# A change to a kernel

A Trainium2 kernel in raw Bass. Each change is traced through the code before it is run; then its result is given, and at the end why.

## The inputs

From the reference program:

~~~python
kernel_name = 'mk_seq_postln_d1_jaxref_r4_c0add1'
_drawn_inputs = setup_inputs
def setup_inputs(seed: int=0):
    np.random.seed(seed)
    _w = jnp.asarray
    def _L0_attn_setup():
        import jax, jax.numpy as jnp
        import numpy as np
        HIDDEN = 256
        STATE = 16
        BATCH = 4
        SEQ = 1024
        LN_EPS = 1e-05
        key = jax.random.key(seed)
        k_x, k_a, k_b, k_c, k_d = jax.random.split(key, 5)
        x = jax.random.normal(k_x, (BATCH, SEQ, HIDDEN), dtype=jnp.float32)
        A = jax.random.normal(k_a, (STATE, STATE), dtype=jnp.float32) * 0.1
        B = jax.random.normal(k_b, (STATE, HIDDEN), dtype=jnp.float32) * 0.1
        C = jax.random.normal(k_c, (HIDDEN, STATE), dtype=jnp.float32) * 0.1
        D = jax.random.normal(k_d, (HIDDEN, HIDDEN), dtype=jnp.float32) * 0.1
        gamma = jnp.ones((HIDDEN,), dtype=jnp.float32)
        beta = jnp.zeros((HIDDEN,), dtype=jnp.float32)
        return {'x': x, 'A': A, 'B': B, 'C': C, 'D': D, 'gamma': gamma, 'beta': beta}
    _L0_attn_in = _L0_attn_setup()
    def _L0_ffn_setup():
        import jax, jax.numpy as jnp
        import numpy as np
        BLOCK = 16
        _GRID = jnp.array([0.0, 0.5, 1.0, 1.5, 2.0, 3.0, 4.0, 6.0], dtype=jnp.float32)
        _MID = jnp.array([0.25, 0.75, 1.25, 1.75, 2.5, 3.5, 5.0], dtype=jnp.float32)
        def fp4_quant_dequant(x):
            shape = x.shape
            xb = x.reshape(shape[:-1] + (shape[-1] // BLOCK, BLOCK))
            scale = jnp.max(jnp.abs(xb), axis=-1, keepdims=True) / 6.0
            scale = jnp.maximum(scale, jnp.float32(1e-12))
            xn = xb / scale
            idx = jnp.searchsorted(_MID, jnp.abs(xn))
            q = _GRID[idx] * jnp.sign(xn) * scale
            return q.reshape(shape)
        def fp4_linear(x, w):
            xq = fp4_quant_dequant(x)
            wq = fp4_quant_dequant(w)
            return jnp.einsum('bsk,nk->bsn', xq, wq)
        key = jax.random.key(seed)
        k1, k2, k3, k4 = jax.random.split(key, 4)
        H, I = (256, 704)
        x = jax.random.normal(k1, (4, 1024, H), dtype=jnp.float32)
        w_gate = jax.random.normal(k2, (I, H), dtype=jnp.float32) * 0.02
        w_up = jax.random.normal(k3, (I, H), dtype=jnp.float32) * 0.02
        w_down = jax.random.normal(k4, (H, I), dtype=jnp.float32) * 0.02
        return {'x': x, 'w_gate': w_gate, 'w_up': w_up, 'w_down': w_down}
    _L0_ffn_in = _L0_ffn_setup()
    _d = {'L0_attn_x': _L0_attn_in['x'], 'L0_attn_A': _L0_attn_in['A'], 'L0_attn_B': _L0_attn_in['B'], 'L0_attn_C': _L0_attn_in['C'], 'L0_attn_D': _L0_attn_in['D'], 'L0_attn_gamma': _L0_attn_in['gamma'], 'L0_attn_beta': _L0_attn_in['beta'], 'L0_ffn_w_gate': _L0_ffn_in['w_gate'], 'L0_ffn_w_up': _L0_ffn_in['w_up'], 'L0_ffn_w_down': _L0_ffn_in['w_down']}
    _x0 = _d['L0_attn_x']
    _d['L0_attn_x'] = jax.random.normal(jax.random.fold_in(jax.random.key(seed), 1), (4, 2048, 256), dtype=_x0.dtype)
    del _x0
    return _d
def setup_inputs(seed=0):
    import zlib
    import numpy as np
    out = dict(_drawn_inputs(seed))
    spreads = {'L0_attn_gamma': (1.0, 0.2), 'L0_attn_beta': (0.0, 0.1)}
    factors = {}
    for name, (base, spread) in spreads.items():
        noise = np.random.default_rng([zlib.crc32(name.encode()), seed]).standard_normal(out[name].shape)
        drawn = base * np.exp(spread * noise) if base else spread * noise
        out[name] = jnp.asarray(drawn.astype(out[name].dtype))
    for name, factor in factors.items():
        out[name] = (out[name] * factor).astype(out[name].dtype)
    return out
~~~

## The kernel

This version passes the check below. Parts that the changes do not touch are left out, as marked.

~~~python
from contextlib import ExitStack
import concourse.bass as bass
from concourse import mybir
F32 = mybir.dt.float32
F32R = mybir.dt.float32r
ALU = mybir.AluOpType
ACT = mybir.ActivationFunctionType
# ... lines 8 to 13 stand in the diff
LEAST = 1.25 * MAGIC
MIN_SCALE = 1e-12
SIXTH = 1.0 / 6.0
SIXTH_UP = (1.0 + 2.0 ** -22) / 6.0
def ssm_fp4_ffn(nc, x, A, B, C, D, gamma, beta, w_gate, w_up, w_down, out):
    BATCH, SEQ, H = x.shape
    N = A.shape[0]
    FF = w_gate.shape[0]
    KH = H // P
    HALVES = BATCH * SEQ // (P * CHUNK)
# ... lines 24 to 30 stand in the diff
    FB = FF // BLOCK
    FH = FF // 2
    GU = 2 * FF
# ... lines 34 to 46 stand in the diff
            return ctx.enter_context(nc.sbuf_tensor(name, shape, dt))
        def bank(name):
            return ctx.enter_context(nc.psum_tensor(name, [P, 512], F32))
        def sem(name):
            return ctx.enter_context(nc.semaphore(name))
        ident = sb("ident", [P, P])
        neg_half = sb("neg_half", [P, 1])
        eps = sb("eps", [P, 1])
# ... lines 55 to 77 stand in the diff
        xRaw = scratch[:, 2 * W_COLS:].rearrange("p (b k) -> p b k", b=2)
        wAm = sb("wAm", [P, 3, W_COLS // BLOCK])
        used = [0]
        def view(width):
            at = used[0]
            used[0] += width
            assert used[0] <= 2 * W_COLS + 2 * CHUNK * H
            return scratch[:, at:at + width]
        hx = view(2 * FF).rearrange("p (b k) -> p b k", b=2)
        hm = view(2 * FF).rearrange("p (b k) -> p b k", b=2)
        silu = view(2 * FF).rearrange("p (b k) -> p b k", b=2)
# ... lines 89 to 91 left out
        x1p = view(RING * H).rearrange("p (b k) -> p b k", b=RING)
        xb = view(RING * H).rearrange("p (b k) -> p b k", b=RING)
        junk = view(H)
        xtHi = sb("xtHi", [P, 2, KH, P], F32R)
        xtLo = sb("xtLo", [P, 2, KH, P], F32R)
# ... lines 97 to 103 stand in the diff
        sum2 = sb("sum2", [P, CHUNK]); nm2t = sb("nm2t", [P, CHUNK]); ss2 = sb("ss2", [P, CHUNK])
        ve2t = sb("ve2t", [P, CHUNK]); rs2 = sb("rs2", [P, CHUNK])
        sum3 = sb("sum3", [P, CHUNK]); nm3t = sb("nm3t", [P, CHUNK]); ss3 = sb("ss3", [P, CHUNK])
        ve3t = sb("ve3t", [P, CHUNK]); rs3 = sb("rs3", [P, CHUNK])
        xAm = sb("xAm", [P, 4, HB]); xSc = sb("xSc", [P, 4, HB]); xRc = sb("xRc", [P, 4, HB])
        hAm = sb("hAm", [P, 4, FB]); hSc = sb("hSc", [P, 4, FB]); hRc = sb("hRc", [P, 4, FB])
        gate = [bank("gate0"), bank("gate1")]
        up = [bank("up0"), bank("up1")]
        yo = bank("yo")
        tx = bank("tx")
# ... lines 114 to 127 stand in the diff
        s_ldx = [sem(f"s_ldx{r}") for r in range(RING)]
        s_st = [sem(f"s_st{r}") for r in range(RING)]
        s_y = sem("s_y"); s_sq1 = sem("s_sq1"); s_ve1 = sem("s_ve1"); s_pow1 = sem("s_pow1")
        s_u = sem("s_u"); s_xb = sem("s_xb"); s_x1p = sem("s_x1p")
        s_nm2 = sem("s_nm2"); s_sq2 = sem("s_sq2"); s_ve2 = sem("s_ve2"); s_pow2 = sem("s_pow2")
        s_x1 = sem("s_x1"); s_amx = sem("s_amx"); s_xnx = sem("s_xnx"); s_mx = sem("s_mx")
        s_gx = sem("s_gx"); s_qx = sem("s_qx"); s_tx = sem("s_tx"); s_xhi = sem("s_xhi"); s_xlo = sem("s_xlo")
        s_gate = [sem("s_gate0"), sem("s_gate1")]; s_up = [sem("s_up0"), sem("s_up1")]
        s_silu = [sem("s_silu0"), sem("s_silu1")]; s_h = [sem("s_h0"), sem("s_h1")]
        s_amh = sem("s_amh"); s_xnh = sem("s_xnh"); s_mh = sem("s_mh"); s_gh = sem("s_gh"); s_qh = sem("s_qh")
        s_ta = sem("s_ta"); s_tb = sem("s_tb"); s_hia = sem("s_hia"); s_hib = sem("s_hib")
        s_loa = sem("s_loa"); s_lob = sem("s_lob"); s_dn = sem("s_dn")
        s_r = sem("s_r"); s_nm3 = sem("s_nm3"); s_sq3 = sem("s_sq3"); s_ve3 = sem("s_ve3")
        s_pow3 = sem("s_pow3"); s_out = sem("s_out")
        s_xam = sem("s_xam"); s_xsc = sem("s_xsc"); s_xsum = sem("s_xsum")
        s_ham = sem("s_ham"); s_hsc = sem("s_hsc"); s_hsum = sem("s_hsum")
        s_dve = sem("s_dve")
        s_act = sem("s_act")
# ... lines 146 to 153 left out
        def run(eng, ops):
# ... lines 155 to 162 left out
            with eng.Fori(PEELED, HALVES) as h:
                for i in range(CHUNK):
                    step(h, i, True)
            for i in range(last):
                step(HALVES, i, False)
        def done(h, m):
            return h * CHUNK + (m + 1)
        def done_dma(h, m):
            return h * (16 * CHUNK // RING) + 16 * (m // RING + 1)
        def w_target(g, low):
            _, what, k, n = W_GROUPS[g]
            src = wbanks[g % 3]
            if what == "gu":
                dst = (wguLo if low else wguHi)[:, :, k * P:(k + n) * P].rearrange("p c (r k) -> p r c k", k=P)
                return dst, src[:, 0:n * KH * P].rearrange("p (r c k) -> p r c k", r=n, c=KH)
            w = wdLo if low else wdHi
            if what == "dA":
                return w[:, 0:KDA, k * P:(k + 1) * P], src[:, :].rearrange("p (c k) -> p c k", k=P)
# ... lines 181 to 186 stand in the diff
            with nc.allow_non_contiguous_dma("small operands"):
                sp.dma_start(aRaw[:, :], A).then_inc(s_small, 16)
                sp.dma_start(bRaw[:, :], B).then_inc(s_small, 16)
                sp.dma_start(cRaw[:, :, :], C.rearrange("(k p) n -> p k n", p=P)).then_inc(s_small, 16)
                sp.dma_start(dRaw[:, :, :], D.rearrange("(k p) d -> p k d", p=P)).then_inc(s_small, 16)
            def load_x(h):
                if h >= 2:
# ... lines 194 to 220 stand in the diff
                j, r = m % CHUNK, m % RING
                tile = h * CHUNK + m
                hh = h + m // CHUNK
                if not isinstance(tile, int) or tile >= RING:
                    sp.wait_ge(s_y, done(h, m - RING))
# ... lines 226 to 232 stand in the diff
                sp.wait_ge(s_out, done(h, m))
                sp.dma_start(out_v[h + m // CHUNK, :, j, :], outTile[:, r, :]).then_inc(s_st[r], 16)
            run(sp, [(load, 0), (store, 6 + RING - 1)])
            for r in range(RING):
                sp.wait_ge(s_st[r], 16 * TILES // RING)
# ... lines 238 to 251 stand in the diff
                pool.wait_ge(s_wam, k + 1)
                nc.gpsimd.tensor_tensor(blocks(wX[:, at:at + n]), blocks(wX[:, at:at + n]),
                                        each_block(wAm[:, 0, b0:b0 + nb], nb), ALU.mult).then_inc(s_wxn, 1)
            def w_scale(k):
                at, n = W_PIECES[k]
# ... lines 257 to 260 left out
            for k in range(len(W_PIECES) + 1):
                if k < len(W_PIECES):
# ... lines 263 to 265 left out
            pool.wait_ge(s_bcast, 32)
            pool.wait_ge(s_wlo, len(W_GROUPS))
            def add_beta(h, m):
                r = m % RING
                pool.wait_ge(s_ldx[r], done_dma(h, m))
                nc.gpsimd.tensor_tensor(xb[:, r, :], xTile[:, r, :], beta_b[:, :], ALU.add).then_inc(s_xb, 1)
            def rstd(src, dst, ready, signal):
                def op(h, m):
                    j = m % CHUNK
                    pool.wait_ge(ready, done(h, m))
                    nc.gpsimd.tensor_tensor(dst[:, j:j + 1], src[:, j:j + 1], neg_half[:, :], ALU.pow).then_inc(signal, 1)
# ... lines 277 to 294 left out
            pow2 = rstd(ve2t, rs2, s_ve2, s_pow2)
            pow3 = rstd(ve3t, rs3, s_ve3, s_pow3)
            run(pool, [(h_norm, 4), (add_beta, 0), (pow1, 0), (x_norm, 1), (h_scale, 4), (x_scale, 1),
# ... lines 298 to 319 stand in the diff
            def xt_copy(u):
                h, t = u // 4, 2 * (u % 4)
                act.wait_ge(s_xt, u + 1)
                src = [yo, up[1]][u % 2][:, :].rearrange("p (t c k) -> p t c k", t=2, c=KH)
                nc.scalar.copy(xT[:, t:t + 2, :, h * P:(h + 1) * P], src).then_inc(s_xtc, 1)
            def w_abs(k):
                at, n = W_PIECES[k]
                act.wait_ge(s_wxn, k + 1)
                nc.scalar.activation(wM[:, at:at + n], wX[:, at:at + n], ACT.Abs, scale=MAGIC).then_inc(s_wm, 1)
            def w_hi(g):
# ... lines 330 to 347 stand in the diff
                act.wait_ge(s_y, done(h, m))
                nc.scalar.activation(junk, yo[:, 0:H], ACT.Square, scale=1.0 / 16.0,
                                     accum_out=ms1[:, j:j + 1]).then_inc(s_sq1, 1)
            def plus_eps(src, dst, scale, ready, signal):
                def op(h, m):
                    j = m % CHUNK
                    act.wait_ge(ready, done(h, m))
                    nc.scalar.activation(dst[:, j:j + 1], src[:, j:j + 1], ACT.Identity, bias=eps[:, :],
                                         scale=scale).then_inc(signal, 1)
                return op
            def neg_mean(src, dst, ready, signal):
                def op(h, m):
                    j = m % CHUNK
                    act.wait_ge(ready, done(h, m))
                    nc.scalar.mul(dst[:, j:j + 1], src[:, j:j + 1], -1.0 / H).then_inc(signal, 1)
                return op
            def spread(buf, ring, mean, dst, ready, signal):
                def op(h, m):
                    j = m % CHUNK
                    act.wait_ge(ready, done(h, m))
                    nc.scalar.activation(junk, buf[:, m % ring, :], ACT.Square, bias=mean[:, j:j + 1],
                                         accum_out=dst[:, j:j + 1]).then_inc(signal, 1)
# ... lines 370 to 373 left out
            def x_hi(h, m):
                act.wait_ge(s_tx, done(h, m))
                nc.scalar.copy(xtHi[:, m % 2, :, :].rearrange("p c k -> p (c k)"), tx[:, 0:H]).then_inc(s_xhi, 1)
# ... lines 377 to 385 left out
            def h_hi_a(h, m):
                act.wait_ge(s_ta, done(h, m))
                nc.scalar.copy(htHi[:, m % 2, 0:KDA, :].rearrange("p c k -> p (c k)"), ta[:, :]).then_inc(s_hia, 1)
            def h_hi_b(h, m):
                act.wait_ge(s_tb, done(h, m))
                nc.scalar.copy(htHi[0:96, m % 2, KDA:, :].rearrange("p c k -> p (c k)"),
                               tb[0:96, 0:2 * P]).then_inc(s_hib, 1)
# ... lines 393 to 403 left out
        def _(dve):
            def own(ins):
                dve_own[0] += 1
                ins.then_inc(s_dve, 1)
                dve.wait_ge(s_dve, dve_own[0])
            dve.wait_ge(s_dT, 1)
            own(nc.vector.tensor_reduce(csum[:, 0:KH], tx[:, :].rearrange("p (c k) -> p c k", c=KH), AX_X, ALU.add))
            own(nc.vector.tensor_scalar(csum[:, KH:2 * KH], csum[:, 0:KH], -1.0 / H, None, ALU.mult))
            for c in range(KH):
                ins = nc.vector.tensor_scalar(dT[:, c, :], tx[:, c * H:(c + 1) * H], csum[:, KH + c:KH + c + 1],
                                              None, ALU.add)
            ins.then_inc(s_dDone, 1)
# ... lines 416 to 426 stand in the diff
                nc.vector.reciprocal(am, up_).then_inc(s_wam, 1)
            def w_round(k):
                at, n = W_PIECES[k]
                wx, wm = wX[:, at:at + n], wM[:, at:at + n]
                dve.wait_ge(s_wm, k + 1)
                own(nc.vector.scalar_tensor_tensor(out=wx, in0=wm, scalar=LEAST, in1=wx, op0=ALU.max, op1=ALU.add))
                nc.vector.scalar_tensor_tensor(out=wm, in0=wm, scalar=LEAST, in1=wx, op0=ALU.max,
                                               op1=ALU.subtract, reverse1=True).then_inc(s_wg, 1)
            def w_lo(g):
                dve.wait_ge(s_whi, g + 1)
# ... lines 437 to 455 stand in the diff
                if k >= 1:
# ... lines 457 to 471 stand in the diff
                dve.wait_ge(s_pow1, done(h, m))
                nc.vector.scalar_tensor_tensor(out=x1p[:, r, :], in0=yo[:, 0:H], scalar=rs1[:, j:j + 1],
                                               in1=gamma_b[:, :], op0=ALU.mult, op1=ALU.mult).then_inc(s_u, 1)
            def add_x(h, m):
                j, r = m % CHUNK, m % RING
                dve.wait_ge(s_xb, done(h, m))
                dve.wait_ge(s_u, done(h, m))
                nc.vector.scalar_tensor_tensor(out=x1p[:, r, :], in0=x1p[:, r, :], scalar=1.0, in1=xb[:, r, :],
                                               op0=ALU.mult, op1=ALU.add,
                                               accum_out=sum2[:, j:j + 1]).then_inc(s_x1p, 1)
            def norm2(h, m):
                j, r = m % CHUNK, m % RING
                dve.wait_ge(s_pow2, done(h, m))
                nc.vector.tensor_scalar(x1[:, j, :], x1p[:, r, :], nm2t[:, j:j + 1], rs2[:, j:j + 1],
                                        ALU.add, ALU.mult).then_inc(s_x1, 1)
# ... lines 487 to 496 left out
            def x_round(h, m):
                v, mg = xq[:, m % 2, :], xm[:, m % 2, :]
                dve.wait_ge(s_mx, done(h, m))
                nc.vector.scalar_tensor_tensor(out=v, in0=mg, scalar=LEAST, in1=v, op0=ALU.max,
                                               op1=ALU.add).then_inc(s_xsum, 1)
                dve.wait_ge(s_xsum, done(h, m))
                nc.vector.scalar_tensor_tensor(out=mg, in0=mg, scalar=LEAST, in1=v, op0=ALU.max,
                                               op1=ALU.subtract, reverse1=True).then_inc(s_gx, 1)
            def x_lo(h, m):
                dve.wait_ge(s_xhi, done(h, m))
                nc.vector.tensor_tensor(xtLo[:, m % 2, :, :].rearrange("p c k -> p (c k)"), tx[:, 0:H],
                                        as_f32(xtHi[:, m % 2, :, :]).rearrange("p c k -> p (c k)"),
                                        ALU.subtract).then_inc(s_xlo, 1)
            def times_up(a):
                def op(h, m):
                    cols = slice(a * FH, (a + 1) * FH)
# ... lines 513 to 528 left out
            def h_round(h, m):
                v, mg = hx[:, m % 2, :], hm[:, m % 2, :]
                dve.wait_ge(s_mh, done(h, m))
                nc.vector.scalar_tensor_tensor(out=v, in0=mg, scalar=LEAST, in1=v, op0=ALU.max,
                                               op1=ALU.add).then_inc(s_hsum, 1)
                dve.wait_ge(s_hsum, done(h, m))
                nc.vector.scalar_tensor_tensor(out=mg, in0=mg, scalar=LEAST, in1=v, op0=ALU.max,
                                               op1=ALU.subtract, reverse1=True).then_inc(s_gh, 1)
            def h_lo_a(h, m):
                dve.wait_ge(s_hia, done(h, m))
                nc.vector.tensor_tensor(htLo[:, m % 2, 0:KDA, :].rearrange("p c k -> p (c k)"), ta[:, :],
                                        as_f32(htHi[:, m % 2, 0:KDA, :]).rearrange("p c k -> p (c k)"),
                                        ALU.subtract).then_inc(s_loa, 1)
            def h_lo_b(h, m):
                dve.wait_ge(s_hib, done(h, m))
                nc.vector.tensor_tensor(htLo[0:96, m % 2, KDA:, :].rearrange("p c k -> p (c k)"), tb[0:96, 0:2 * P],
                                        as_f32(htHi[0:96, m % 2, KDA:, :]).rearrange("p c k -> p (c k)"),
                                        ALU.subtract).then_inc(s_lob, 1)
# ... lines 547 to 552 left out
            def norm3(h, m):
# ... lines 554 to 556 left out
                if not isinstance(tile, int) or tile >= RING:
                    dve.wait_ge(s_st[r], done_dma(h, m - RING))
                nc.vector.tensor_scalar(outTile[:, r, :], x1[:, j, :], nm3t[:, j:j + 1], rs3[:, j:j + 1],
                                        ALU.add, ALU.mult).then_inc(s_out, 1)
# ... lines 561 to 564 left out
        def _(pe):
            pe.wait_ge(s_small, 64)
            pe.wait_ge(s_const, 2)
            for c in range(KH):
                for k in range(KH):
                    ins = nc.tensor.transpose(tx[:, c * H + k * P:c * H + (k + 1) * P],
                                              dRaw[:, k, c * P:(c + 1) * P], ident[:, :])
            ins.then_inc(s_dT, 1)
            for k in range(KH):
                ins = nc.tensor.transpose(ta[0:N, k * P:(k + 1) * P], cRaw[:, k, :], ident[:, :])
            ins.then_inc(s_dT, 1)
            def pw(e):
# ... lines 577 to 596 stand in the diff
                                 start=True, stop=True).then_inc(s_g, 1)
            def x_transposes(u):
                h, t = u // 4, 2 * (u % 4)
                if t == 0:
                    pe.wait_ge(s_xload[h % 2], 16 * (h // 2 + 1))
                if u >= 2:
                    pe.wait_ge(s_xtc, u - 1)
                to = [yo, up[1]][u % 2]
                for q in range(2 * KH):
                    ins = nc.tensor.transpose(to[:, q * P:(q + 1) * P],
                                              xRaw[:, h % 2, (t * KH + q) * P:(t * KH + q + 1) * P], ident[:, :])
                ins.then_inc(s_xt, 1)
            def w_transposes(g):
                piece, what, k, n = W_GROUPS[g]
                pe.wait_ge(s_wq, piece + 1)
                if g >= 3:
                    pe.wait_ge(s_wlo, g - 2)
                to = wbanks[g % 3]
                if what == "gu":
                    for q in range(n * KH):
                        at = k * H + q * P
                        ins = nc.tensor.transpose(to[:, q * P:(q + 1) * P], wM[:, at:at + P], ident[:, :])
                else:
                    for q, (row, rows) in enumerate(KD[:KDA] if what == "dA" else KD[KDA:]):
# ... lines 621 to 675 stand in the diff
                if not isinstance(tile, int) or tile >= 1:
                    pe.wait_ge(s_xlo, done(h, m - 1))
                for c in range(KH):
                    ins = nc.tensor.transpose(tx[:, c * P:(c + 1) * P], xm[:, m % 2, c * P:(c + 1) * P], ident[:, :])
                ins.then_inc(s_tx, 1)
            def ffn_up(banks, weights_at, ready, signal, a):
                def op(h, m):
                    tile = h * CHUNK + m
                    cols = slice(weights_at + a * FH, weights_at + (a + 1) * FH)
# ... lines 685 to 687 left out
                    split_products(banks[a][:, 0:FH],
                                   [((xtHi[:, m % 2, c, :], xtLo[:, m % 2, c, :]),
                                     (wguHi[:, c, cols], wguLo[:, c, cols])) for c in range(KH)]).then_inc(signal[a], 1)
                return op
            def h_turn_a(h, m):
# ... lines 693 to 696 left out
                for q, (row, rows) in enumerate(KD[:KDA]):
                    ins = nc.tensor.transpose(ta[0:rows, q * P:(q + 1) * P], hm[:, m % 2, row:row + rows], ident[:, :])
                ins.then_inc(s_ta, 1)
            def h_turn_b(h, m):
# ... lines 701 to 704 left out
                for q, (row, rows) in enumerate(KD[KDA:]):
                    ins = nc.tensor.transpose(tb[0:rows, q * P:(q + 1) * P], hm[:, m % 2, row:row + rows], ident[:, :])
                ins.then_inc(s_tb, 1)
# ... lines 708 to 737 left out
    for i, (shape, dtype) in enumerate(_OUTS):
# ... lines 739 to 744 left out
~~~

## The check

Each version is built for the chip and then run in the instruction-level simulator with its race detector on. The run must end, and the outputs must be finite and agree with the reference within bounds. A version can fail by a data race, a semaphore race, a deadlock, NaN or inf, wrong values, a read of memory that it has not written, or a refusal by the build. The simulator fills memory that was never written with NaN and refuses most reads of bytes that still belong to an earlier tile. The race detector takes semaphore waits and drains, with what follows from them, as order. Queue order serves between TensorE's matmuls and transposes, except in the row-tile case below; on another engine it does not order a compute instruction's write after an earlier compute instruction's read, whatever the distance. It also counts as data races, when nothing orders them, two engines on one PSUM bank and 32-partition quadrant, reads included; two matmuls from different row tiles of one tiling mode into one bank and quadrant; and two Pool instructions in which different Q7 cores both read or both write the same 16 partitions, the cores being counted from each operand's start partition. A wait on an engine's compute instruction covers its earlier compute instructions. Most reads of SBUF or PSUM bytes last written under another tensor's name are refused, padding included.

## Change 1, to the kernel above

~~~diff
--- before.py
+++ after.py
@@ -8,6 +8,7 @@
 AX_X = mybir.AxisListType.X
 P = 128
 CHUNK = 8
+SUPER = 8
 BLOCK = 16
 LN_EPS = 1e-5
 MAGIC = float(2 ** 22)
@@ -24,7 +25,12 @@
     TILES = HALVES * CHUNK
     CHUNKS = BATCH * SEQ // CHUNK
     CPB = SEQ // CHUNK
-    ROUNDS = CPB.bit_length() - 1
+    SPB = CPB // SUPER
+    SUPERS = BATCH * SPB
+    ROUNDS = SPB.bit_length() - 1
+    LOG_C = CHUNK.bit_length() - 1
+    LOG_S = SUPER.bit_length() - 1
+    SQUARES = LOG_C + LOG_S + ROUNDS
     PAIRS = CHUNKS // 512
     BPP = BATCH // PAIRS
     HB = H // BLOCK
@@ -34,13 +40,17 @@
     KD = [(0, 128), (128, 128), (256, 128), (384, 128), (512, 96), (608, 96)]
     KDA = 4
     NKD = len(KD)
-    assert CHUNK * N == P and H == 2 * P and FF == 704 and PAIRS == 2 and 2 * GU // P == 22
+    assert CHUNK * N == P and SUPER == CHUNK and SUPERS == P and H == 2 * P and FF == 704 and PAIRS == 2 and 2 * GU // P == 22
     WG_ROWS = GU // P
     W_COLS = WG_ROWS * H + KH * FF
     W_PIECES = [(0, 3 * H), (3 * H, 3 * H), (6 * H, 3 * H), (9 * H, 2 * H),
                 (WG_ROWS * H, FF), (WG_ROWS * H + FF, FF)]
     W_GROUPS = [(0, "gu", 0, 2), (1, "gu", 2, 2), (1, "gu", 4, 2), (2, "gu", 6, 2), (2, "gu", 8, 1),
                 (3, "gu", 9, 2), (4, "dA", 0, 0), (4, "dB", 0, 0), (5, "dA", 1, 0), (5, "dB", 1, 0)]
+    STATES_AFTER = {4 * KH * b + 4 * KH + 1: b for b in range(BATCH - 1)}
+    GROUPS_FROM = max(STATES_AFTER)
+    LAST_AFTER = {u + 2: b for u, b in STATES_AFTER.items()}
+    ABS_AFTER = {9: (0, 1, 2), 13: (3,), 17: (4, 5)}
     RING = 4
     with ExitStack() as ctx:
         def sb(name, shape, dt=F32):
@@ -55,23 +65,27 @@
         gamma_b = sb("gamma_b", [P, H])
         beta_b = sb("beta_b", [P, H])
         dT = sb("dT", [P, KH, H])
-        cPad = sb("cPad", [P, CHUNK, H])
+        cStack = sb("cStack", [3 * N, H], F32R)
         wguHi = sb("wguHi", [P, KH, GU], F32R)
         wguLo = sb("wguLo", [P, KH, GU], F32R)
         wdHi = sb("wdHi", [P, NKD, H], F32R)
         wdLo = sb("wdLo", [P, NKD, H], F32R)
         xT = sb("xT", [P, CHUNK, KH, CHUNKS])
-        states = sb("states", [P, CHUNKS])
+        statesHi = sb("statesHi", [P, CHUNKS], F32R)
+        statesLo = sb("statesLo", [P, CHUNKS], F32R)
         dRaw = sb("dRaw", [P, KH, H])
         cRaw = sb("cRaw", [P, KH, N])
         aRaw = sb("aRaw", [N, N])
         bRaw = sb("bRaw", [N, H])
-        cT = sb("cT", [N, H])
         csum = sb("csum", [P, 4])
-        power = sb("power", [N, 2 * (3 + ROUNDS), N])
+        power = sb("power", [N, 2 * SQUARES, N])
         qRev = sb("qRev", [N, CHUNK + 1, N])
         gPad = sb("gPad", [P, KH, 2 * P - N])
-        carry = sb("carry", [N, BATCH, CPB + 1])
+        sRev = sb("sRev", [N, 2 * SUPER, N])
+        fLast = sb("fLast", [N, CHUNKS])
+        eLast = sb("eLast", [N, SUPERS])
+        carry = sb("carry", [N, BATCH, SPB + 1])
+        enter = sb("enter", [P, SUPERS])
         scratch = sb("scratch", [P, 2 * W_COLS + 2 * CHUNK * H])
         wX = scratch[:, 0:W_COLS]
         wM = scratch[:, W_COLS:2 * W_COLS]
@@ -97,7 +111,10 @@
         htHi = sb("htHi", [P, 2, NKD, P], F32R)
         htLo = sb("htLo", [P, 2, NKD, P], F32R)
         xtTile = sb("xtTile", [P, RING, KH, P])
-        stTile = sb("stTile", [P, RING, P])
+        stTile = sb("stTile", [3 * N, RING, P], F32R)
+        qPad = xtTile[:, :, :, :].rearrange("p b c k -> p (b c) k")
+        cHi = xtHi[0:N, 0, :, :].rearrange("p c k -> p (c k)")
+        cLo = xtLo[0:N, 0, :, :].rearrange("p c k -> p (c k)")
         xTile = view(RING * H).rearrange("p (b k) -> p b k", b=RING)
         outTile = view(RING * H).rearrange("p (b k) -> p b k", b=RING)
         ms1 = sb("ms1", [P, CHUNK]); ve1t = sb("ve1t", [P, CHUNK]); rs1 = sb("rs1", [P, CHUNK])
@@ -114,14 +131,16 @@
         ta = bank("ta")
         tb = bank("tb")
         wbanks = [ta, tb, tx]
-        s_small = sem("s_small"); s_bcast = sem("s_bcast"); s_wload = sem("s_wload")
+        s_small = sem("s_small"); s_bcast = sem("s_bcast")
+        s_wload = [sem(f"s_wload{q}") for q in range(4)]
         s_xload = [sem("s_xload0"), sem("s_xload1")]
-        s_const = sem("s_const"); s_cpad0 = sem("s_cpad0"); s_cpad = sem("s_cpad")
-        s_dT = sem("s_dT"); s_dSum = sem("s_dSum"); s_dDone = sem("s_dDone")
+        s_const = sem("s_const"); s_qpad0 = sem("s_qpad0"); s_qpad = sem("s_qpad"); s_cstack = sem("s_cstack")
+        s_dT = sem("s_dT"); s_dDone = sem("s_dDone")
         s_pw = sem("s_pw"); s_pwc = sem("s_pwc"); s_g = sem("s_g"); s_gc = sem("s_gc")
         s_xt = sem("s_xt"); s_xtc = sem("s_xtc")
-        s_loc = sem("s_loc"); s_locc = sem("s_locc"); s_rnd = sem("s_rnd"); s_rndc = sem("s_rndc")
-        s_in = sem("s_in"); s_states = sem("s_states")
+        s_loc = sem("s_loc"); s_last = sem("s_last"); s_ent0 = sem("s_ent0"); s_elast = sem("s_elast")
+        s_rnd = sem("s_rnd"); s_rndc = sem("s_rndc"); s_ent = sem("s_ent"); s_entc = sem("s_entc")
+        s_st_ps = sem("s_st_ps"); s_sthi = sem("s_sthi"); s_states = sem("s_states")
         s_wam = sem("s_wam"); s_wxn = sem("s_wxn"); s_wm = sem("s_wm"); s_wg = sem("s_wg")
         s_wq = sem("s_wq"); s_wt = sem("s_wt"); s_whi = sem("s_whi"); s_wlo = sem("s_wlo")
         s_ld = [sem(f"s_ld{r}") for r in range(RING)]
@@ -181,6 +200,10 @@
             return w[0:96, KDA:, k * P:(k + 1) * P], src[0:96, 0:2 * P].rearrange("p (c k) -> p c k", k=P)
         def as_f32(ap):
             return ap.bitcast(F32)
+        def last_chunks(c):
+            return fLast[:, :].rearrange("p (b s c) -> p b s c", b=BATCH, c=SUPER)[:, :, :, c]
+        def to_sup(ap):
+            return ap.rearrange("p (b s) -> p b s", b=BATCH)
         block = ctx.enter_context(nc.Block())
         @block.sync
         def _(sp):
@@ -194,27 +217,38 @@
                     sp.wait_ge(s_xt, 4 * (h - 1))
                 sp.dma_start(xRaw[:, h % 2, :], x_v[h].rearrange("p t d -> p (t d)")).then_inc(s_xload[h % 2], 16)
             load_x(0)
+            load_x(1)
             wg = wX[:, 0:WG_ROWS * H].rearrange("p (r k) -> p r k", k=H)
             full = FF // P
             part = FF - full * P
-            sp.dma_start(wg[:, 0:full, :], w_gate[0:full * P, :].rearrange("(r p) k -> p r k", p=P)).then_inc(s_wload, 16)
-            sp.dma_start(wg[0:part, full, :], w_gate[full * P:FF, :]).then_inc(s_wload, 16)
-            sp.dma_start(wg[part:P, full, :], w_up[0:P - part, :]).then_inc(s_wload, 16)
-            load_x(1)
+            rows3 = W_PIECES[0][1] // H
+            def gate_rows(a, b):
+                return w_gate[a * P:b * P, :].rearrange("(r p) k -> p r k", p=P)
+            sp.dma_start(wg[:, 0:rows3, :], gate_rows(0, rows3)).then_inc(s_wload[0], 16)
+            sp.dma_start(wg[:, rows3:full, :], gate_rows(rows3, full)).then_inc(s_wload[1], 16)
+            sp.dma_start(wg[0:part, full, :], w_gate[full * P:FF, :]).then_inc(s_wload[1], 16)
+            sp.dma_start(wg[part:P, full, :], w_up[0:P - part, :]).then_inc(s_wload[1], 16)
+            load_x(2)
             sp.dma_start(wg[:, full + 1:WG_ROWS, :],
-                         w_up[P - part:FF, :].rearrange("(r p) k -> p r k", p=P)).then_inc(s_wload, 16)
+                         w_up[P - part:FF, :].rearrange("(r p) k -> p r k", p=P)).then_inc(s_wload[2], 16)
+            load_x(3)
             sp.dma_start(wX[:, WG_ROWS * H:].rearrange("p (r k) -> p r k", k=FF),
-                         w_down.rearrange("(r p) k -> p r k", p=P)).then_inc(s_wload, 16)
+                         w_down.rearrange("(r p) k -> p r k", p=P)).then_inc(s_wload[3], 16)
             sp.dma_start(gamma_b[:, :], gamma.unsqueeze(0).to_broadcast([P, H])).then_inc(s_bcast, 16)
             sp.dma_start(beta_b[:, :], beta.unsqueeze(0).to_broadcast([P, H])).then_inc(s_bcast, 16)
-            sp.wait_ge(s_cpad0, 1)
             sp.wait_ge(s_dDone, 2)
-            for t in range(CHUNK):
-                r = CHUNK - 1 - t
-                sp.dma_start(cPad[N * r:N * r + N, t, :], cT[:, :]).then_inc(s_cpad, 16)
-            for h in range(2, HALVES):
+            for q, part_ in enumerate((cHi, cLo, cHi)):
+                sp.dma_start(cStack[N * q:N * q + N, :], part_).then_inc(s_cstack, 16)
+            sp.wait_ge(s_qpad0, 1)
+            sp.wait_ge(s_gc, KH)
+            for c in range(SUPER):
+                r = SUPER - 1 - c
+                sp.dma_start(qPad[N * r:N * r + N, c, :],
+                             qRev[:, 0:CHUNK, :].rearrange("p a n -> p (a n)")).then_inc(s_qpad, 16)
+            for h in range(4, HALVES):
                 load_x(h)
             sp.wait_ge(s_states, PAIRS)
+            sp.wait_ge(s_sthi, PAIRS)
             sp.wait_ge(s_xtc, 4 * HALVES)
             sp.wait_ge(s_wlo, len(W_GROUPS))
             def load(h, m):
@@ -226,7 +260,9 @@
                     sp.wait_ge(s_xb, done(h, m - RING))
                 cols = bass.ds(hh * P, P)
                 sp.dma_start(xtTile[:, r, :, :], xT[:, j, :, cols]).then_inc(s_ld[r], 16)
-                sp.dma_start(stTile[:, r, :], states[:, cols]).then_inc(s_ld[r], 16)
+                rows = slice(N * (CHUNK - 1 - j), N * (CHUNK - j))
+                for q, part_ in enumerate((statesHi, statesHi, statesLo)):
+                    sp.dma_start(stTile[N * q:N * q + N, r, :], part_[rows, cols]).then_inc(s_ld[r], 16)
                 sp.dma_start(xTile[:, r, :], x_v[hh, :, j, :]).then_inc(s_ldx[r], 16)
             def store(h, m):
                 j, r = m % CHUNK, m % RING
@@ -238,14 +274,15 @@
         @block.gpsimd
         def _(pool):
             nc.gpsimd.memset(ident[:, :], 0.0).then_inc(s_const, 1)
-            nc.gpsimd.memset(cPad[:, :, :], 0.0).then_inc(s_cpad0, 1)
             nc.gpsimd.memset(neg_half[:, :], -0.5)
             nc.gpsimd.memset(eps[:, :], LN_EPS)
             nc.gpsimd.memset(gPad[:, :, P:], 0.0)
             nc.gpsimd.memset(carry[:, :, 0:1], 0.0)
+            nc.gpsimd.memset(sRev[:, SUPER + 1:, :], 0.0)
             pool.wait_ge(s_const, 1)
             nc.gpsimd.affine_select(out=ident[:, :], in_=ident[:, :], compare_op=ALU.not_equal, fill=1.0,
                                     base=0, pattern=[[-1, P]], channel_multiplier=1).then_inc(s_const, 1)
+            nc.gpsimd.memset(qPad, 0.0).then_inc(s_qpad0, 1)
             def w_norm(k):
                 at, n = W_PIECES[k]
                 b0, nb = at // BLOCK, n // BLOCK
@@ -298,22 +335,28 @@
                        (pow2, 0), (pow3, 6)])
         @block.scalar
         def _(act):
-            def power_copy(k, dst, cols, signal=s_pwc):
+            def power_copy(k, dst, cols):
                 act.wait_ge(s_pw, k)
-                nc.scalar.copy(dst, yo[0:N, cols[0]:cols[1]].rearrange("p (a n) -> p a n", n=N)).then_inc(signal, 1)
+                nc.scalar.copy(dst, up[0][0:N, cols[0]:cols[1]].rearrange("p (a n) -> p a n", n=N)).then_inc(s_pwc, 1)
+            def powers(e):
+                if e == 0:
+                    power_copy(1, power[:, 1:2, :], (0, N))
+                    power_copy(1, qRev[:, CHUNK - 1:CHUNK, :], (0, N))
+                    return
+                power_copy(e + 1, power[:, 2 * e:2 * e + 2, :], (0, 2 * N))
+                if e == LOG_C:
+                    power_copy(e + 1, sRev[:, SUPER - 1:SUPER, :], (N, 2 * N))
+                if e <= LOG_C + LOG_S:
+                    rev, e0 = (qRev, e) if e <= LOG_C else (sRev, e - LOG_C)
+                    n_new = 2 ** (e0 - 1)
+                    power_copy(e + 1, rev[:, CHUNK - 2 ** e0:CHUNK - n_new, :], (2 * N, (2 + n_new) * N))
             act.wait_ge(s_small, 64)
             act.wait_ge(s_const, 2)
             nc.scalar.copy(power[:, 0, :], aRaw[:, :]).then_inc(s_pwc, 1)
             nc.scalar.copy(qRev[:, CHUNK, :], ident[0:N, 0:N]).then_inc(s_pwc, 1)
-            power_copy(1, power[:, 1:2, :], (0, N))
-            nc.scalar.copy(qRev[:, 7:8, :], yo[0:N, 0:N].rearrange("p (a n) -> p a n", n=N)).then_inc(s_pwc, 1)
-            for e in range(1, 4):
-                n_new = 2 ** (e - 1)
-                power_copy(e + 1, power[:, 2 * e:2 * e + 2, :], (0, 2 * N))
-                j0 = CHUNK - 2 ** e
-                power_copy(e + 1, qRev[:, j0:j0 + n_new, :], (2 * N, (2 + n_new) * N))
-            for e in range(4, 3 + ROUNDS):
-                power_copy(e + 1, power[:, 2 * e:2 * e + 2, :], (0, 2 * N))
+            nc.scalar.copy(sRev[:, SUPER, :], ident[0:N, 0:N]).then_inc(s_pwc, 1)
+            for e in range(LOG_C + 1):
+                powers(e)
             for c in range(KH):
                 act.wait_ge(s_g, c + 1)
                 nc.scalar.copy(gPad[:, c, 0:P], gate[c][:, 0:P]).then_inc(s_gc, 1)
@@ -330,18 +373,28 @@
                 act.wait_ge(s_wt, g + 1)
                 dst, src = w_target(g, 0)
                 nc.scalar.copy(dst, src).then_inc(s_whi, 1)
-            wk, wg_ = 0, 0
+            def last_states(b):
+                act.wait_ge(s_loc, b + 1)
+                cols = slice(b % BPP * CPB, (b % BPP + 1) * CPB)
+                nc.scalar.copy(fLast[:, b * CPB:(b + 1) * CPB], gate[b // BPP][0:N, cols]).then_inc(s_last, 1)
             for u in range(4 * HALVES):
                 xt_copy(u)
-                if u % 3 == 2 and wk < len(W_PIECES):
-                    w_abs(wk)
-                    wk += 1
-            while wk < len(W_PIECES):
-                w_abs(wk)
-                wk += 1
-            while wg_ < len(W_GROUPS):
-                w_hi(wg_)
-                wg_ += 1
+                if LOG_C + 1 + u < SQUARES:
+                    powers(LOG_C + 1 + u)
+                for k in ABS_AFTER.get(u, ()):
+                    w_abs(k)
+                if u in LAST_AFTER:
+                    last_states(LAST_AFTER[u])
+                if u >= GROUPS_FROM:
+                    w_hi(u - GROUPS_FROM)
+            for g in range(4 * HALVES - GROUPS_FROM, len(W_GROUPS)):
+                w_hi(g)
+            last_states(BATCH - 1)
+            act.wait_ge(s_ent0, 1)
+            nc.scalar.copy(eLast[:, :], up[0][0:N, 0:SUPERS]).then_inc(s_elast, 1)
+            for p in range(PAIRS):
+                act.wait_ge(s_st_ps, p + 1)
+                nc.scalar.copy(statesHi[:, p * 512:(p + 1) * 512], gate[p][:, :]).then_inc(s_sthi, 1)
             act.wait_ge(s_wlo, len(W_GROUPS))
             def mean_square(h, m):
                 j = m % CHUNK
@@ -416,11 +469,16 @@
             dve.wait_ge(s_dT, 2)
             own(nc.vector.tensor_reduce(csum[0:N, 0:1], ta[0:N, 0:H], AX_X, ALU.add))
             own(nc.vector.tensor_scalar(csum[0:N, 1:2], csum[0:N, 0:1], -1.0 / H, None, ALU.mult))
-            nc.vector.tensor_scalar(cT[:, :], ta[0:N, 0:H], csum[0:N, 1:2], None, ALU.add).then_inc(s_dDone, 1)
+            own(nc.vector.tensor_scalar(cHi, ta[0:N, 0:H], csum[0:N, 1:2], None, ALU.add))
+            nc.vector.scalar_tensor_tensor(out=cLo, in0=ta[0:N, 0:H], scalar=csum[0:N, 1:2], in1=as_f32(cHi),
+                                           op0=ALU.add, op1=ALU.subtract).then_inc(s_dDone, 1)
             def w_scales(k):
                 at, n = W_PIECES[k]
                 b0, nb = at // BLOCK, n // BLOCK
                 am, sc, up_ = (wAm[:, q, b0:b0 + nb] for q in range(3))
+                for q, (first, count) in enumerate(((0, 1), (1, 3), (2, 1), (4, 1))):
+                    if k == first:
+                        dve.wait_ge(s_wload[q], 16 * count)
                 own(nc.vector.tensor_reduce(am, blocks(wX[:, at:at + n]), AX_X, ALU.max, apply_absolute_value=True))
                 nc.vector.tensor_scalar(sc, am, SIXTH, MIN_SCALE, ALU.mult, ALU.max)
                 own(nc.vector.tensor_scalar(up_, am, SIXTH_UP, MIN_SCALE, ALU.mult, ALU.max))
@@ -437,19 +495,17 @@
                 hi, _ = w_target(g, 0)
                 dst, src = w_target(g, 1)
                 nc.vector.tensor_tensor(dst, src, as_f32(hi), ALU.subtract).then_inc(s_wlo, 1)
-            def local(p):
-                dve.wait_ge(s_loc, p + 1)
-                nc.vector.tensor_copy(states[:, p * 512:(p + 1) * 512], gate[p][:, :])
-                nc.vector.tensor_copy(carry[:, p * BPP:(p + 1) * BPP, 1:],
-                                      gate[p][0:N, :].rearrange("p (b c) -> p b c", b=BPP)).then_inc(s_locc, 1)
-            def doubling(k, p):
+            def add_within():
+                dve.wait_ge(s_rnd, 1)
+                dve.wait_ge(s_last, BATCH)
+                nc.vector.tensor_tensor(carry[:, :, 1:], to_sup(up[0][0:N, P:2 * P]), last_chunks(SUPER - 1),
+                                        ALU.add).then_inc(s_rndc, 1)
+            def doubling(k):
                 d = 2 ** k
-                dve.wait_ge(s_rnd, k * PAIRS + p + 1)
-                cur = carry[:, p * BPP:(p + 1) * BPP, 1 + d:]
-                add = up[0] if p == 0 else tb
-                nc.vector.tensor_tensor(cur, cur, add[0:N, :].rearrange("p (b c) -> p b c", b=BPP)[:, :, 0:CPB - d],
+                dve.wait_ge(s_rnd, k + 2)
+                cur = carry[:, :, 1 + d:]
+                nc.vector.tensor_tensor(cur, cur, to_sup(up[0][0:N, P:2 * P])[:, :, 0:SPB - d],
                                         ALU.add).then_inc(s_rndc, 1)
-            dve.wait_ge(s_wload, 80)
             for k in range(len(W_PIECES) + 1):
                 if k < len(W_PIECES):
                     w_scales(k)
@@ -457,15 +513,16 @@
                     w_round(k - 1)
             for g in range(len(W_GROUPS)):
                 w_lo(g)
+            add_within()
+            for k in range(ROUNDS):
+                doubling(k)
+            dve.wait_ge(s_ent, 1)
+            nc.vector.tensor_copy(enter[:, :], up[0][:, 0:SUPERS]).then_inc(s_entc, 1)
             for p in range(PAIRS):
-                local(p)
-            for k in range(ROUNDS):
-                for p in range(PAIRS):
-                    doubling(k, p)
-            for p in range(PAIRS):
-                dve.wait_ge(s_in, p + 1)
-                st = states[:, p * 512:(p + 1) * 512]
-                nc.vector.tensor_tensor(st, st, gate[p][:, :], ALU.add).then_inc(s_states, 1)
+                dve.wait_ge(s_sthi, p + 1)
+                cols = slice(p * 512, (p + 1) * 512)
+                nc.vector.tensor_tensor(statesLo[:, cols], gate[p][:, :], as_f32(statesHi[:, cols]),
+                                        ALU.subtract).then_inc(s_states, 1)
             dve.wait_ge(s_bcast, 32)
             def scale_gamma(h, m):
                 j, r = m % CHUNK, m % RING
@@ -577,20 +634,29 @@
                 return power[:, 2 * e, :]
             def pwT(e):
                 return power[:, 2 * e + 1, :]
-            nc.tensor.transpose(yo[0:N, 0:N], aRaw[:, :], ident[0:N, 0:N]).then_inc(s_pw, 1)
-            pe.wait_ge(s_pwc, 4)
-            copies = 4
-            for e in range(1, 3 + ROUNDS):
-                nc.tensor.matmul(yo[0:N, 0:N], pwT(e - 1), pw(e - 1), start=True, stop=True)
-                ins = nc.tensor.matmul(yo[0:N, N:2 * N], pw(e - 1), pwT(e - 1), start=True, stop=True)
-                if e <= 3:
-                    n_new = 2 ** (e - 1)
-                    ins = nc.tensor.matmul(yo[0:N, 2 * N:(2 + n_new) * N], pw(e - 1),
-                                           qRev[:, CHUNK - n_new:CHUNK, :].rearrange("p a n -> p (a n)"),
+            copies = [3]
+            def powers(e):
+                pe.wait_ge(s_pwc, copies[0])
+                if e == 0:
+                    nc.tensor.transpose(up[0][0:N, 0:N], aRaw[:, :], ident[0:N, 0:N]).then_inc(s_pw, 1)
+                    copies[0] += 2
+                    return
+                nc.tensor.matmul(up[0][0:N, 0:N], pwT(e - 1), pw(e - 1), start=True, stop=True)
+                ins = nc.tensor.matmul(up[0][0:N, N:2 * N], pw(e - 1), pwT(e - 1), start=True, stop=True)
+                copies[0] += 1
+                if e == LOG_C:
+                    copies[0] += 1
+                if e <= LOG_C + LOG_S:
+                    rev, e0 = (qRev, e) if e <= LOG_C else (sRev, e - LOG_C)
+                    n_new = 2 ** (e0 - 1)
+                    ins = nc.tensor.matmul(up[0][0:N, 2 * N:(2 + n_new) * N], pw(e - 1),
+                                           rev[:, CHUNK - n_new:CHUNK, :].rearrange("p a n -> p (a n)"),
                                            start=True, stop=True)
+                    copies[0] += 1
                 ins.then_inc(s_pw, 1)
-                copies += 2 if e <= 3 else 1
-                pe.wait_ge(s_pwc, copies)
+            for e in range(LOG_C + 1):
+                powers(e)
+            pe.wait_ge(s_pwc, copies[0])
             for c in range(KH):
                 nc.tensor.matmul(gate[c][:, 0:P], bRaw[:, c * P:(c + 1) * P],
                                  qRev[:, 1:CHUNK + 1, :].rearrange("p a n -> p (a n)"),
@@ -621,55 +687,75 @@
                         at = WG_ROWS * H + k * FF + row
                         ins = nc.tensor.transpose(to[0:rows, q * P:(q + 1) * P], wM[:, at:at + rows], ident[:, :])
                 ins.then_inc(s_wt, 1)
-            def chunk_states(p):
+            def chunk_states(b):
+                if b == 0:
+                    pe.wait_ge(s_gc, KH)
+                pe.wait_ge(s_xtc, 4 * KH * (b + 1))
                 for t in range(CHUNK):
                     for c in range(KH):
-                        ins = nc.tensor.matmul(gate[p][:, :], gPad[:, c, N * t:N * t + P],
-                                               xT[:, t, c, p * 512:(p + 1) * 512],
-                                               start=(t == 0 and c == 0), stop=(t == CHUNK - 1 and c == KH - 1))
+                        ins = nc.tensor.matmul(gate[b // BPP][:, b % BPP * CPB:(b % BPP + 1) * CPB],
+                                               gPad[:, c, N * t:N * t + P], xT[:, t, c, b * CPB:(b + 1) * CPB],
+                                               start=(t == 0 and c == 0), stop=(t == CHUNK - 1 and c == KH - 1),
+                                               skip_group_check=True)
                 ins.then_inc(s_loc, 1)
-            for u in range(2 * HALVES):
+            def flat(ap):
+                return ap.rearrange("p a n -> p (a n)")
+            for u in range(4 * HALVES):
                 x_transposes(u)
-            pe.wait_ge(s_gc, KH)
-            pe.wait_ge(s_xtc, 2 * HALVES)
-            chunk_states(0)
-            for u in range(2 * HALVES, 4 * HALVES):
-                x_transposes(u)
-            pe.wait_ge(s_xtc, 4 * HALVES)
-            chunk_states(1)
-            pe.wait_ge(s_dDone, 2)
-            for g in range(len(W_GROUPS)):
+                if LOG_C + 1 + u < SQUARES:
+                    powers(LOG_C + 1 + u)
+                if u in STATES_AFTER:
+                    chunk_states(STATES_AFTER[u])
+                if u == GROUPS_FROM:
+                    pe.wait_ge(s_dDone, 2)
+                if u >= GROUPS_FROM:
+                    w_transposes(u - GROUPS_FROM)
+            for g in range(4 * HALVES - GROUPS_FROM, len(W_GROUPS)):
                 w_transposes(g)
+            chunk_states(BATCH - 1)
+            pe.wait_ge(s_last, BATCH)
+            pe.wait_ge(s_pwc, copies[0])
+            for c in range(SUPER - 1):
+                ins = nc.tensor.matmul(up[0][:, 0:SUPERS], flat(sRev[:, 2 + c:2 + c + SUPER, :]), last_chunks(c),
+                                       start=(c == 0), stop=(c == SUPER - 2), skip_group_check=True)
+            ins.then_inc(s_ent0, 1)
+            pe.wait_ge(s_elast, 1)
+            nc.tensor.matmul(up[0][0:N, P:2 * P], pwT(LOG_C), eLast[:, :], start=True, stop=True,
+                             skip_group_check=True).then_inc(s_rnd, 1)
+            for k in range(ROUNDS):
+                pe.wait_ge(s_rndc, k + 1)
+                nc.tensor.matmul(up[0][0:N, P:2 * P], pwT(LOG_C + LOG_S + k), carry[:, :, 1:], start=True, stop=True,
+                                 skip_group_check=True).then_inc(s_rnd, 1)
+            pe.wait_ge(s_rndc, ROUNDS + 1)
+            nc.tensor.matmul(up[0][:, 0:SUPERS], flat(sRev[:, 1:1 + SUPER, :]), carry[:, :, 0:SPB], start=False,
+                             stop=True, skip_group_check=True).then_inc(s_ent, 1)
+            pe.wait_ge(s_entc, 1)
+            pe.wait_ge(s_qpad, 16 * SUPER)
+            for p in range(PAIRS):
+                cols = gate[p][:, :].rearrange("p (s c) -> p s c", c=SUPER)
+                for c in range(SUPER):
+                    ins = nc.tensor.matmul(cols[:, :, c], qPad[:, c, :], enter[:, p * SUPERS // PAIRS:(p + 1) * SUPERS // PAIRS],
+                                           start=False, stop=True, skip_group_check=True)
+                ins.then_inc(s_st_ps, 1)
+            pe.wait_ge(s_states, PAIRS)
             pe.wait_ge(s_wlo, len(W_GROUPS))
-            pe.wait_ge(s_locc, PAIRS)
-            for k in range(ROUNDS):
-                for p in range(PAIRS):
-                    if k >= 1:
-                        pe.wait_ge(s_rndc, (k - 1) * PAIRS + p + 1)
-                    nc.tensor.matmul((up[0] if p == 0 else tb)[0:N, :], pwT(3 + k),
-                                     carry[:, p * BPP:(p + 1) * BPP, 1:], start=True, stop=True).then_inc(s_rnd, 1)
-            for p in range(PAIRS):
-                pe.wait_ge(s_rndc, (ROUNDS - 1) * PAIRS + p + 1)
-                nc.tensor.matmul(gate[p][:, :], qRev[:, 0:CHUNK, :].rearrange("p a n -> p (a n)"),
-                                 carry[:, p * BPP:(p + 1) * BPP, 0:CPB], start=True, stop=True).then_inc(s_in, 1)
-            pe.wait_ge(s_states, PAIRS)
-            pe.wait_ge(s_cpad, 16 * CHUNK)
+            pe.wait_ge(s_cstack, 48)
             def split_products(to, terms):
                 passes = [(l, r) for (lh, ll), (rh, rl) in terms for l, r in ((lh, rh), (lh, rl), (ll, rh))]
                 for q, (l, r) in enumerate(passes):
                     ins = nc.tensor.matmul(to, l, r, start=(q == 0), stop=(q == len(passes) - 1))
                 return ins
             def layer(h, m):
-                j, r = m % CHUNK, m % RING
+                r = m % RING
                 tile = h * CHUNK + m
-                pe.wait_ge(s_ld[r], 2 * done_dma(h, m))
+                pe.wait_ge(s_ld[r], 4 * done_dma(h, m))
                 if not isinstance(tile, int) or tile >= 6:
                     pe.wait_ge(s_r, done(h, m - 6))
                 elif tile >= 1:
                     pe.wait_ge(s_u, done(h, m - 1))
                 for c in range(KH):
                     nc.tensor.matmul(yo[:, 0:H], xtTile[:, r, c, :], dT[:, c, :], start=(c == 0), stop=False)
-                nc.tensor.matmul(yo[:, 0:H], stTile[:, r, :], cPad[:, j, :], start=False, stop=True).then_inc(s_y, 1)
+                nc.tensor.matmul(yo[:, 0:H], stTile[:, r, :], cStack[:, :], start=False, stop=True).then_inc(s_y, 1)
             def x_turn(h, m):
                 tile = h * CHUNK + m
                 pe.wait_ge(s_qx, done(h, m))
~~~

### Trace

1. Hunks in order.
 - Constants: SUPER=8, SPB=256/8=32, SUPERS=128, ROUNDS=5, LOG_C=LOG_S=3, SQUARES=11. STATES_AFTER={9:0,17:1,25:2}, GROUPS_FROM=25, LAST_AFTER={11:0,19:1,27:2}.
 - Buffers: cPad, states and cT go. cStack, statesHi/Lo, sRev, fLast, eLast and enter come; carry shrinks. qPad aliases xtTile; cHi and cLo alias xtHi and xtLo.
 - Semaphores: s_wload becomes four. s_qpad, s_cstack, s_last, s_ent and others are added.
 - SP: weight loads are interleaved with load_x; cStack and qPad are built by DMA; stTile takes three DMAs.
 - Pool: memsets of sRev and qPad.
 - ACT: powers read up[0]; last_states, eLast and statesHi copies.
 - DVE: cHi/cLo, per-piece load waits, add_within, doubling, enter, statesLo.
 - PE: powers in up[0], chunk_states per batch, a two-level carry in up[0], a correction accumulated into gate, K=48 stTile matmul.

2. Space: removed 8+4+1 KiB plus about 3.5 KiB of carry; added 1+8+1+4+0.5+0.5 KiB. The total falls, so no sum is needed.

3. SP hunk, deadlock question. load_x(2) waits `4 * (h - 1)`=4 on s_xt and load_x(3) waits 8. PE reaches u=7 with halves 0 and 1 alone. ACT's `ABS_AFTER` at u=9 needs pieces 0 to 2, whose last DMA needs only s_xt>=4; pieces 4 and 5 at u=17 need s_wload[3], behind s_xt>=8. load_x(4) stands behind s_dDone>=2, s_qpad0 and s_gc>=2, all reached before the x loop or independently of it. No cycle appears.

4. Weight waits: `((0, 1), (1, 3), (2, 1), (4, 1))`. Piece 0 is rows 0-2; piece 1 is rows 3-5, three DMAs, 48; pieces 2 and 3 are rows 6-10, one DMA; pieces 4 and 5 are w_down. Each wait asks for the full count on its own semaphore.

5. Powers. PE starts with copies=3, matching power[0], qRev[8] and sRev[8]. e=0 adds 2 (5); e=1 and 2 add 2 each (9); e=3 adds 3 (12); e=4..6 add 2 each (18); e=7..10 add 1 each (22). ACT's `powers` makes the same numbers of copies. PE overwrites up[0] only after `pe.wait_ge(s_pwc, copies[0])`, so ACT's reads are finished.

6. sRev and Pool. `memset(sRev[:, SUPER + 1:, :], 0.0)` precedes the affine_select that brings s_const to 2, and PE waits for 2. The highest index read is 2+6+7=15 of 16. sRev[7] comes from columns N:2N at e=3, the transpose of A^8, in agreement with qRev[7]. Written before read.

7. Aliases. cHi goes through `own`, cLo raises s_dDone to 2, then SP copies them. PE waits `s_cstack, 48` before any layer, so x_hi cannot overwrite cHi too soon. qPad is cleared (s_qpad0), filled by eight DMAs, and waited at 128. SP reloads xtTile after s_states, which follows PE's reads through s_st_ps and s_sthi. That suspicion has its answer in those waits.

8. Layer. stTile receives Hi, Hi, Lo against cStack cHi, cLo, cHi: the right three products. Rows 16*(7-j) match the old cPad placement. Four DMAs per slot give `4 * done_dma`.

9. gate conflicts between engines. last_states(0) runs on ACT at u=11. PE writes the same bank again in chunk_states(1), after x_transposes(17), which waits s_xtc>=16, so xt_copy(15) and the earlier ACT work are complete. last_states(2) at u=27 precedes chunk_states(3), behind s_xtc>=32. Ordered.

10. Tail ordering. s_loc, s_last, s_ent0, s_elast, s_rnd/s_rndc (1 to 6), s_ent, s_entc, s_st_ps, s_sthi and s_states form one chain, and each hand-over of up[0] or gate[p] has its wait. ACT reading gate[1] beside DVE reading gate[0] uses different banks. No race is seen.

11. Written bits in gate. With BPP=2, b=0 writes gate[0] columns 0:256 and b=1 writes columns 256:512 of the same bank, each with `start=(t == 0 and c == 0)`. Does b=1's start matter to b=0? The Trainium skill's page "PSUM — Partial Sum Buffer" states that a first_mm matmul clears written bits over the whole 2 KiB bank in the quadrants it writes, leaving data. So after b=1's first matmul, bits of columns 0:256 are clear in all four quadrants; later b=1 matmuls set only 256:512. Batch 0's data is intact, and fLast is copied correctly. The same holds for b=2 once b=3 starts in gate[1].

12. Who relies on those bits? The tail issues `nc.tensor.matmul(cols[:, :, c], qPad[:, c, :], enter[...], start=False`. For p=0, c=0, it addresses columns 0, 8, ..., 504, that is 64 super-chunks, the first 32 in batch 0. There the bit is clear, so the product overwrites the local states; columns 256 upward accumulate. c=1..7 touch other columns and do the same. No later matmul restores the sum: statesHi and statesLo are taken from gate right after. Batches 0 and 2 keep only A^(t+1) times the entering state. `skip_group_check=True` changes no bits by anything printed here.

13. up[0] shows a second case. The sum over c sets bits on columns 0:128 of all quadrants. Then `up[0][0:N, P:2 * P]` runs with start=True, writing partitions 0-15, so quadrant 0's bits are cleared across the bank. The final `start=False` matmul into `up[0][:, 0:SUPERS]` overwrites partitions 0-31, blocks r=0 and 1, dropping the within-super part of the state entering chunks 7 and 6. Partitions 32-127 accumulate as meant.

14. Size of the error. B is 0.1 normal over 256 columns, so a local input term is about 1.6 per state, and C times the state is of order 0.6 beside D x of about 1.6. Losing the local states in two of four batches shifts y considerably before the layer norm. All values stay finite: overwritten elements hold real products, and nothing unwritten is read.

15. Weighing. Build, ordering and counts close on the printed lines, though the left-out lines of w_scale and h_norm are unseen. The bit clearing of step 11 occurs on every schedule, because PE issues in a fixed order; step 13 adds a smaller error. The forecast is a run that ends with finite outputs which differ from the reference.

Verdict before the run: it gives wrong values (chance of passing: 6 in 100).

### Result

The version was refused by the build.

~~~text
ValueError: only gpsimd can initiate dmas that cast (dtypes that differ, or float32r to float32r), but attempted to cast in_=AP(tensor=SBTensorHandle(name='xtHi', shape=VecI64([128, 2, 2, 128]), dtype=dt.float32r, base_partition=0, manual_sbuf_range=None, manual_base_name=None, donated_from=None), offset=0, ap=[[512, 16], [1, 256]], const_val=None, runtime_checks=(), dep_tracking_offset=None) to out=AP(tensor=SBTensorHandle(name='cStack', shape=VecI64([48, 256]), dtype=dt.float32r, base_partition=0, manual_sbuf_range=None, manual_base_name=None, donated_from=None), offset=0, ap=[[256, 16], [1, 256]], const_val=None, runtime_checks=(), dep_tracking_offset=None)
  line 827, in kernel: ssm_fp4_ffn(nc, *args)
  line 208, in ssm_fp4_ffn: @block.sync
  line 241, in _: sp.dma_start(cStack[N * q:N * q + N, :], part_).then_inc(s_cstack, 16)
~~~

## Trying a fix

The message refuses the sync-queue copy from `xtHi`, offset 0, pattern [512, 16], [1, 256], to `cStack`: it is the q=0 pass, `cHi` into rows 0 to 15. Both sides are `float32r`, which counts as a cast, reserved to gpsimd. The change declared `cStack` F32R; its `cLo` pass and the three `stTile` loads from `statesHi` and `statesLo` make the same slip. The values are already rounded, so a bit copy is wanted: `as_f32` on both sides keeps the queue and the counts. Behind the refusal stand the cleared written bits of steps 11 to 13. Batches 1 and 3 must open without `start`, since batches 0 and 2 already cleared their banks. The carry rounds must leave `up[0]`; `up[1]` is free once `s_last` reaches 4.

~~~diff
--- before.py
+++ after.py
@@ -239,5 +239,5 @@
             sp.wait_ge(s_dDone, 2)
             for q, part_ in enumerate((cHi, cLo, cHi)):
-                sp.dma_start(cStack[N * q:N * q + N, :], part_).then_inc(s_cstack, 16)
+                sp.dma_start(as_f32(cStack[N * q:N * q + N, :]), as_f32(part_)).then_inc(s_cstack, 16)
             sp.wait_ge(s_qpad0, 1)
             sp.wait_ge(s_gc, KH)
@@ -263,5 +263,5 @@
                 rows = slice(N * (CHUNK - 1 - j), N * (CHUNK - j))
                 for q, part_ in enumerate((statesHi, statesHi, statesLo)):
-                    sp.dma_start(stTile[N * q:N * q + N, r, :], part_[rows, cols]).then_inc(s_ld[r], 16)
+                    sp.dma_start(as_f32(stTile[N * q:N * q + N, r, :]), as_f32(part_[:, :])[rows, cols]).then_inc(s_ld[r], 16)
                 sp.dma_start(xTile[:, r, :], x_v[hh, :, j, :]).then_inc(s_ldx[r], 16)
             def store(h, m):
@@ -499,5 +499,5 @@
                 dve.wait_ge(s_rnd, 1)
                 dve.wait_ge(s_last, BATCH)
-                nc.vector.tensor_tensor(carry[:, :, 1:], to_sup(up[0][0:N, P:2 * P]), last_chunks(SUPER - 1),
+                nc.vector.tensor_tensor(carry[:, :, 1:], to_sup(up[1][0:N, P:2 * P]), last_chunks(SUPER - 1),
                                         ALU.add).then_inc(s_rndc, 1)
             def doubling(k):
@@ -505,5 +505,5 @@
                 dve.wait_ge(s_rnd, k + 2)
                 cur = carry[:, :, 1 + d:]
-                nc.vector.tensor_tensor(cur, cur, to_sup(up[0][0:N, P:2 * P])[:, :, 0:SPB - d],
+                nc.vector.tensor_tensor(cur, cur, to_sup(up[1][0:N, P:2 * P])[:, :, 0:SPB - d],
                                         ALU.add).then_inc(s_rndc, 1)
             for k in range(len(W_PIECES) + 1):
@@ -696,5 +696,5 @@
                         ins = nc.tensor.matmul(gate[b // BPP][:, b % BPP * CPB:(b % BPP + 1) * CPB],
                                                gPad[:, c, N * t:N * t + P], xT[:, t, c, b * CPB:(b + 1) * CPB],
-                                               start=(t == 0 and c == 0), stop=(t == CHUNK - 1 and c == KH - 1),
+                                               start=(b % BPP == 0 and t == 0 and c == 0), stop=(t == CHUNK - 1 and c == KH - 1),
                                                skip_group_check=True)
                 ins.then_inc(s_loc, 1)
@@ -721,9 +721,9 @@
             ins.then_inc(s_ent0, 1)
             pe.wait_ge(s_elast, 1)
-            nc.tensor.matmul(up[0][0:N, P:2 * P], pwT(LOG_C), eLast[:, :], start=True, stop=True,
+            nc.tensor.matmul(up[1][0:N, P:2 * P], pwT(LOG_C), eLast[:, :], start=True, stop=True,
                              skip_group_check=True).then_inc(s_rnd, 1)
             for k in range(ROUNDS):
                 pe.wait_ge(s_rndc, k + 1)
-                nc.tensor.matmul(up[0][0:N, P:2 * P], pwT(LOG_C + LOG_S + k), carry[:, :, 1:], start=True, stop=True,
+                nc.tensor.matmul(up[1][0:N, P:2 * P], pwT(LOG_C + LOG_S + k), carry[:, :, 1:], start=True, stop=True,
                                  skip_group_check=True).then_inc(s_rnd, 1)
             pe.wait_ge(s_rndc, ROUNDS + 1)
~~~

The copies become F32 to F32 with the same bytes and counts. The gate bits survive until `enter` is added, and those of `up[0]` columns 0 to 127 survive the rounds. ACT's last copy out of `up[1]` precedes `last_states(3)`, so PE may write there. What remains is a build that wants F32R matmul operands written as F32R, or a hidden race; a pass is more likely than not. Chance of passing: 66 in 100.

The patched version passed the check.

The run confirms that the seven edits together build and pass the simulator; the patched version was not run on a chip. The patch cures the fault and gives up no part of the change. The written-bit hunks were not tested alone, so neither their need nor the forecast wrong values is proven. "The carry rounds must leave `up[0]`" is too strong: the sum over `c` and its later addition could move to another bank instead.

## Why change 1 failed

The rule that decides the case is one of dtype and issuing engine. The Trainium skill's page "DMA: Bandwidth & Descriptors" states that a float32r source is read as float32, so that a float32r destination always casts, and that a cast during a DMA belongs to GpSimd. Before the change, `cT`, `cPad`, `states` and `stTile` had the default F32, so SP's copies between them cast nothing.

On a chip. The build refuses this version, so no program exists and nothing reaches a chip.

The trace in hindsight. Step 7 passed the failing DMA with "then SP copies them", and step 8 checked `stTile` only for term order, rows and the count `4 * done_dma`. Neither looked at the dtypes of the two sides. The printed declarations `cStack = sb("cStack", [3 * N, H], F32R)` and `xtHi = sb("xtHi", [P, 2, KH, P], F32R)`, beside `sp.dma_start` and the DMA page's sentence on float32r, show the refusal before any run.

Step 15's claim that the build closes on the printed lines is therefore false: no step tested these operands' dtypes. Step 1 also omitted the F32R typing.

The written-bit faults of steps 11 to 13 follow from the PSUM page, and their column and partition counts hold on a recount. The failing build stopped before either could show, and the patched version mends both together with the dtypes, so no run shows the wrong values of the verdict. A build refusal would rank ahead of them anyway.

To carry over. When a change retypes buffers to float32r, check every DMA that touches them: a float32r destination counts as a cast even from a float32r source, and only GpSimd may issue it. Viewing both operands as float32, as the patch does, makes it a plain copy.
